# A change to a kernel

A Trainium2 kernel in raw Bass. Each change is traced through the code before it is run; then its result is given, and at the end why.

## The inputs

From the reference program:

~~~python
kernel_name = 'mk_flamingo_gated_d2_seqx_r4_0fda9f'
~~~

The reference program's inputs, by name, type and shape:

~~~text
x: float32 [16, 256, 256]
ctx_1024: float32 [16, 77, 256]
mask_BxS2_bf0: bool [16, 77]
g_xattn: float32 [2]
g_ffn: float32 [2]
L0_xattn_wq: float32 [256, 256]
L0_xattn_bq: float32 [256]
L0_xattn_wk: float32 [256, 256]
L0_xattn_bk: float32 [256]
L0_xattn_wv: float32 [256, 256]
L0_xattn_bv: float32 [256]
L0_xattn_wo: float32 [256, 256]
L0_xattn_bo: float32 [256]
L0_ffn_gate_w: float32 [8, 256]
L0_ffn_w1: float32 [8, 256, 256]
L0_ffn_b1: float32 [8, 256]
L0_ffn_w2: float32 [8, 256, 256]
L0_ffn_b2: float32 [8, 256]
L0_ffn_w3: float32 [8, 256, 256]
L0_ffn_b3: float32 [8, 256]
L0_ffn_sw1: float32 [512, 256]
L0_ffn_sw2: float32 [512, 256]
L0_ffn_sw3: float32 [256, 512]
L1_xattn_Wv: float32 [256, 256]
L1_xattn_Wk: float32 [256, 256]
L1_xattn_Wq: float32 [256, 256]
L1_xattn_Wo: float32 [256, 256]
L1_xattn_bo: float32 [256]
L1_ffn_wg: float32 [256, 16]
L1_ffn_bg: float32 [16]
L1_ffn_w1: float32 [16, 256, 64]
L1_ffn_b1: float32 [16, 64]
L1_ffn_w2: float32 [16, 64, 256]
L1_ffn_b2: float32 [16, 256]
L1_ffn_gamma: float32 [256]
L1_ffn_beta: float32 [256]
~~~

## The kernel

This version passes the check below. Parts that the changes do not touch are left out, as marked.

~~~python
from contextlib import ExitStack
import concourse.bass as bass
from concourse import mybir
ALU = mybir.AluOpType
ACT = mybir.ActivationFunctionType
F32 = mybir.dt.float32
BF16 = mybir.dt.bfloat16
F16 = mybir.dt.float16
F32R = mybir.dt.float32r
U8 = mybir.dt.uint8
AX = mybir.AxisListType
P = 128
B, S, D = 16, 256, 256
SK = 77
H, HD = 16, 16
KC = D // P
NT = B * S // P
TB = S // P
GT = 4
NG = NT // GT
GN = GT * P
HG = 4
V1 = HD + 1
E0, E1 = 8, 16
# ... lines 25 to 36 left out
def build(nc, a, out):
    ctx = ExitStack()
    with ctx:
        def sb(name, shape, dt=F32):
            return ctx.enter_context(nc.sbuf_tensor(name, shape, dt))
        def sem(name):
            return ctx.enter_context(nc.semaphore(name))
        X = sb("X", [P, NT, D])
# ... lines 45 to 49 left out
        ident = const(P)
# ... lines 51 to 62 left out
        tg = sb("tg", [P, 4])
# ... lines 64 to 80 left out
        R0 = {n: sb("r_" + n, [P, GT * E0]) for n in ("a", "b", "oh1", "oh2")}
        rm = sb("rm", [P, 5, NT])
        prob = sb("prob", [P, GT, E0])
        chosen = sb("chosen", [P, GT, E0])
        psp = sb("psp", [P, GT, 3 * E0], BF16)
        prs = sb("prs", [P, 2, GT * E0])
# ... lines 87 to 89 left out
        def tmp(stack, name, shape, dt=F32):
            return stack.enter_context(nc.sbuf_tensor(name, shape, dt))[(slice(None),) * len(shape)]
# ... lines 92 to 117 left out
        xn4 = tmp(ctx, "xn4", [P, GT, D])
        xT = tmp(ctx, "xT", [P, 2, KC, GN], F32R)
        with over() as f0:
            with over() as raw:
                w0_raw = tmp(raw, "w0_raw", [P, E0, 3, 2, KC * D])
                sw12_raw = tmp(raw, "sw12_raw", [P, 2, 2, KC * I0])
                sw3_raw = tmp(raw, "sw3_raw", [P, 2, I0 // P * D])
            w0 = tmp(f0, "w0", [P, E0, 3, 2, KC * D], F32R)
            sw12 = tmp(f0, "sw12", [P, 2, 2, KC * I0], F32R)
            sw3 = tmp(f0, "sw3", [P, 2, I0 // P * D], F32R)
            pb = tmp(f0, "pb", [P, 2, GN])
            x23 = tmp(f0, "x23", [P, KC, GN])
            sil, swf = pb, x23
            yT = tmp(f0, "yT", [P, KC, GN])
            mb = tmp(f0, "mb", [P, GN], BF16)
            with over() as shared:
                swi = tmp(shared, "swi", [P, 2, I0 // P, GN], F32R)
# ... lines 135 to 137 left out
        with over() as f1:
            with over() as raw:
                w1f_raw = tmp(raw, "w1f_raw", [P, 2, KC * E1 * F1])
                w2f_raw = tmp(raw, "w2f_raw", [P, 2, C1 * D])
            w1f = tmp(f1, "w1f", [P, 2, KC * E1 * F1], F32R)
            w2f = tmp(f1, "w2f", [P, 2, C1 * D], F32R)
# ... lines 144 to 147 left out
            xn4b = tmp(f1, "xn4b", [P, GT, D])
# ... lines 149 to 160 left out
            z = tmp(f1, "z", [P, GT, D])
            zs = tmp(f1, "zs", [P, 4, GT])
            zraw = tmp(f1, "zraw", [P, GT, 6])
            zmean = tmp(f1, "zmean", [P, GT])
            zrstd = tmp(f1, "zrstd", [P, GT])
        ps = ctx.enter_context(nc.psum_tensor("ps", [P, 8, 512], F32))
        L = {n: sem("ld_" + n) for n in ("const", "small", "x", "kv", "attn0", "shared", "feed0", "attn1", "ctx1", "feed1", "late")}
        Le = [sem(f"ld_expert{e}") for e in range(E0)]
        names = """prep cst tanh stc stat statc wsh wsl csh csl kps kcp kl vps vf vh vl vp vc vmk
            xn xnTps xnT xl qps q ql kbd sc mx sub ex ph pl ptps pt pv osum rec on oTps oT ol y res res2 bn
            stg chk fxn fxTps fxT fxf fxl lps rst rex sel0 pTps pTc gA gAs gB gG gGh gGl zps zcp
            pps pb mb ups u hf hh hl x3ps x3 x3m x2ps x23 acc yps0 fres fbn wh wl sh sl rws b2
            lgps lgc rst1 rex1 smps smc rt dps tk sel selT selg hps gelu mps hm hmh hml hmr yps z zbn zst zmn
            zpow zn zo out bsp msk""".split()
        s = {n: sem("s_" + n) for n in names}
        def wait(e, key, v):
            if isinstance(v, int) and v <= 0:
                return
            e.wait_ge(s[key], v)
# ... lines 180 to 185 left out
        def group_of(x, g):
            return x[:, g * GT:(g + 1) * GT, :] if isinstance(g, int) else x[:, bass.ds(g * GT, GT), :]
# ... lines 188 to 191 left out
        def _(sp):
            def ld(key, dst, src):
                sp.dma_start(dst, src).then_inc(L[key], 16)
# ... lines 195 to 204 left out
            ld("shared", sw12_raw[:, :, 1, :], a["sw12"])
            ld("shared", sw3_raw[:, 1, :], a["sw3"])
            for e in range(E0):
                sp.dma_start(w0_raw[:, e, :, 1, :], a["feed0"][:, e]).then_inc(Le[e], 16)
            wait(sp, "fres", NG)
# ... lines 210 to 212 left out
            ld("feed1", w1f_raw[:, 1, :], a["w1f"])
            ld("feed1", w2f_raw[:, 1, :], a["w2f"])
# ... lines 215 to 223 left out
            for g in range(NG):
                wait(sp, "zo", 2 * (g + 1))
                sp.dma_start(out[:, GT * g:GT * (g + 1), :], X[:, GT * g:GT * (g + 1), :]).then_inc(s["out"], 16)
            wait(sp, "out", 16 * NG)
        @block.gpsimd
        def _(pool):
# ... lines 230 to 237 left out
            def split(key, n, hi, lo, src):
                pool.tensor_copy(hi, src).then_inc(s[key], 1)
                wait(pool, key, n + 1)
                pool.tensor_tensor(lo, src, hi, ALU.subtract).then_inc(s[key], 1)
            def attention(l):
                base = NT * l
                for b in range(B):
                    heads = [Vb[:, k, b, :].rearrange("s (h d) -> s h d", h=H)[:, :, 0:HD] for k in (1, 2)]
                    wait(pool, "vl", B * l + b + 1)
                    split("vp", 2 * (B * l + b), heads[0], heads[1],
                          vr[:, b % 2, :].rearrange("s (h d) -> s h d", h=H))
                def halve(t, k):
                    for j in range(2):
# ... lines 251 to 256 left out
                        pool.tensor_tensor(Phl[k % 2][:, 1, hs, :], Pf[:, hs, :], Phl[k % 2][:, 0, hs, :],
                                           ALU.subtract).then_inc(s["pl"], 1)
# ... lines 259 to 266 left out
                with pool.Fori(4, NT - 4, 4) as t0:
# ... lines 268 to 271 left out
                    halve(NT - 4 + k, k)
                    bias(NT - 6 + k)
                bias(NT - 2)
# ... lines 275 to 283 stand in the diff
                        if e > 0:
                            wait(pool, "acc", 2 * n - 1 + hf)
# ... lines 286 to 307 stand in the diff
                wait(pool, "zst", 5 * g + 5)
                pool.tensor_tensor(zrstd, zs[:, 3, :], mhalf[:, 0:GT], ALU.pow).then_inc(s["zpow"], 1)
            wait(pool, "selT", 16 * B)
            feed1(0)
            with pool.Fori(1, NG) as g:
                feed1(g)
        @block.scalar
        def _(act):
            act.dma_start(X[:, 0:NT // 2, :], a["x"][:, 0:NT // 2, :]).then_inc(L["x"], 16)
            act.dma_start(X[:, NT // 2:NT, :], a["x"][:, NT // 2:NT, :]).then_inc(L["x"], 16)
            act.wait_ge(L["attn0"], 16)
            raw = wattn_raw[:, :, 1, :]
            act.mul(wattn[:, 0, 0, :], raw[:, 0], HD ** -0.5).then_inc(s["wsh"], 1)
            act.copy(wattn[:, 1:4, 0, :], raw[:, 1:4]).then_inc(s["wsh"], 1)
            act.wait_ge(L["kv"], 16)
            act.copy(ctxT[:, 0], ctx_raw[:, 1]).then_inc(s["csh"], 1)
            act.wait_ge(L["const"], 32)
            act.activation(tg[:, :], gates, ACT.Tanh).then_inc(s["tanh"], 1)
            def kv(l):
                if l == 1:
                    act.wait_ge(L["attn1"], 16)
                    act.copy(wattn[:, :, 0, :], wattn_raw[:, :, 1, :]).then_inc(s["wsh"], 1)
                    act.wait_ge(L["ctx1"], 16)
                    act.copy(ctxT[:, 0], ctx_raw[:, 1]).then_inc(s["csh"], 1)
                for oc in range(KC):
                    for n in range(3):
# ... lines 334 to 340 left out
                        else:
                            act.copy(kT[:, 0, oc, lo:hi], src).then_inc(s["kcp"], 1)
                for b in range(B):
# ... lines 344 to 348 left out
                    else:
                        wait(act, "vps", B * l + b + 1)
                        act.copy(dst, ps[0:SK, 2 + b % 2, 0:D].rearrange("s (h d) -> s h d", h=H)
                                 ).then_inc(s["vh"], 1)
            def xnT_copy(v):
                wait(act, "xnTps", v + 1)
                act.copy(xnT_a[:, 0], ps[:, 6, 0:D].rearrange("p (k t) -> p k t", k=KC)).then_inc(s["xnT"], 1)
# ... lines 356 to 367 left out
            def pt_copy(g, v):
                wait(act, "ptps", 4 * v + (g + 1))
                act.copy(PT[:, g].rearrange("s l h t -> s (l h t)"), ps[0:SK, 4 + g % 2, :].bitcast(F16)
                         ).then_inc(s["pt"], 1)
            def oT_copy(v):
                wait(act, "oTps", v + 1)
                act.copy(oT[:, 0], ps[:, 7, 0:D].rearrange("p (k t) -> p k t", k=KC)).then_inc(s["oT"], 1)
            def attention(l):
                base = NT * l
                def values(b, kb):
# ... lines 378 to 380 left out
                    act.copy(Vc[kb].rearrange("s h k d -> s k h d"), src.rearrange("s k (h d) -> s k h d", h=H)
                             ).then_inc(s["vc"], 1)
                def step(t, b=True, c=True, n=True, x=True, vb=None, kb=0):
                    v = t + base
                    if n:
                        xnT_copy(v + 1)
                    if b:
                        pt_copy(0, v + (-1))
                    if x:
                        exp(0, v)
                    if n:
                        q_copy(l, v + 1)
                    if b:
                        pt_copy(1, v + (-1))
                    if x:
                        exp(1, v)
                    if c:
                        oT_copy(v + (-2))
                    if b:
                        pt_copy(2, v + (-1))
                        pt_copy(3, v + (-1))
                    if vb is not None:
                        values(vb, kb)
# ... lines 404 to 411 left out
                def entry(k, b0):
                    return b0 + (k // TB + 1) if k % TB == TB - 1 else None
                for k in range(4):
                    step(k, b=k >= 1, c=k >= 2, vb=entry(k, 0), kb=(k // TB + 1) % 2)
                with act.Fori(2, (NT - 4) // TB, 2) as b0:
                    for k in range(4):
                        step(b0 * TB + k, vb=entry(k, b0), kb=(k // TB + 1) % 2)
                for t in range(NT - 4, NT + 2):
                    k = t % 4
                    step(t, b=t <= NT, n=t + 1 < NT, x=t < NT, kb=(k // TB + 1) % 2,
                         vb=entry(k, B - 2) if t < NT - 1 else None)
            def xT_copy(v, dst, first_bank=0):
# ... lines 424 to 432 stand in the diff
                    if ic < 4:
                        if ic == 0:
                            wait(act, "x23", 2 * E0 * g)
                        wait(act, "gA", 4 * g + ic + 1)
                        if ic >= 2:
                            wait(act, "gG", 4 * g + ic - 1)
                        act.activation(sil[:, ic % 2, :], bank(2 * (ic % 2)), ACT.Silu).then_inc(s["gAs"], 1)
                    if ic >= 1:
                        wait(act, "gG", 4 * g + ic)
                        act.copy(swi[:, 0, ic - 1, :], swf[:, (ic - 1) % 2, :]).then_inc(s["gGh"], 1)
                wait(act, "pTps", g + 1)
                act.copy(pT[:, :], ps[0:3 * E0, 6, 0:GN // 2].bitcast(BF16)).then_inc(s["pTc"], 1)
                for oc in range(KC):
                    if oc == 0:
                        wait(act, "yps0", g)
                    wait(act, "zps", 2 * g + oc + 1)
# ... lines 449 to 454 stand in the diff
                    elif e == 0:
                        wait(act, "gG", 4 * g + 4)
                    wait(act, "pps", n + 1)
                    act.copy(pb[:, e % 2, :], bank(6)).then_inc(s["pb"], 1)
                    wait(act, "x2ps", 2 * n)
                    for oc in range(KC):
                        wait(act, "u", 2 * n + oc + 1)
                        act.activation(u[:, oc, :], u[:, oc, :], ACT.Silu, bias=b1c[:, e, oc:oc + 1]
# ... lines 463 to 468 stand in the diff
                for c in range(C1):
                    m = g * C1 + c
                    wait(act, "hps", m + 1)
                    wait(act, "hm", m - 1)
                    act.activation(hgf[:, c % 2, :], bank(c % 2), ACT.Gelu, bias=b1f[:, c:c + 1]
                                   ).then_inc(s["gelu"], 1)
                    wait(act, "hm", m + 1)
# ... lines 476 to 484 stand in the diff
                xT_copy(g + NG, (xT, xTb)[k][:, 0], 2 * k)
            router1(0, 0)
            router1(1, 1)
            with act.Fori(2, NG, 2) as g:
# ... lines 489 to 492 left out
            for k in range(NT // 4):
                wait(act, "smps", k + 1)
                act.copy(smT[:, k * 512:(k + 1) * 512], ps[0:E1, 4 + k % 2, :]).then_inc(s["smc"], 1)
            feed1(0)
            with act.Fori(1, NG) as g:
                feed1(g)
        @block.vector
        def _(v):
            def stats(k):
# ... lines 502 to 508 left out
                link(v.tensor_tensor(st[:, 0, :], me, mo, ALU.subtract))
# ... lines 510 to 517 left out
            def context_lo(k):
                wait(v, "csh", k)
                v.tensor_tensor(ctxT[:, 1], ctx_raw[:, 1], ctxT[:, 0], ALU.subtract).then_inc(s["csl"], 1)
            raw = wattn_raw[:, :, 1, :]
            wait(v, "wsh", 1)
            v.scalar_tensor_tensor(wattn[:, 0, 1, :], raw[:, 0], HD ** -0.5, wattn[:, 0, 0, :],
                                   ALU.mult, ALU.subtract).then_inc(s["wsl"], 1)
            wait(v, "wsh", 2)
            v.tensor_tensor(wattn[:, 1:4, 1, :], raw[:, 1:4], wattn[:, 1:4, 0, :], ALU.subtract
                            ).then_inc(s["wsl"], 1)
            context_lo(1)
            v.wait_ge(L["const"], 32)
            v.wait_ge(L["small"], 16 * 5)
# ... lines 531 to 534 left out
            v.tensor_tensor(rw[:, 1, :], gates_raw, rw[:, 0, :], ALU.subtract).then_inc(s["rws"], 1)
            v.wait_ge(s["tanh"], 1)
            for r, g in ((1, 0), (2, 1), (3, 3), (4, 3)):
                v.tensor_scalar(rows[:, r, :], rows[:, r, :], tg[:, g:g + 1], None, ALU.mult).then_inc(s["msk"], 1)
            v.tensor_scalar(bqk[:, 0, :], bqk[:, 0, :], HD ** -0.5, None, ALU.mult).then_inc(s["msk"], 1)
            def kv(l):
                if l == 1:
                    wait(v, "wsh", 3)
                    v.tensor_tensor(wattn[:, :, 1, :], wattn_raw[:, :, 1, :], wattn[:, :, 0, :],
                                    ALU.subtract).then_inc(s["wsl"], 1)
                    context_lo(2)
                for oc in range(KC):
                    for n in range(3):
# ... lines 548 to 551 left out
                        if l == 0:
                            v.scalar_tensor_tensor(kT[:, 1, oc, lo:hi], src, bqk[:, 1, oc:oc + 1],
                                                   kT[:, 0, oc, lo:hi], ALU.add, ALU.subtract).then_inc(s["kl"], 1)
                        else:
                            v.tensor_tensor(kT[:, 1, oc, lo:hi], src, kT[:, 0, oc, lo:hi], ALU.subtract
# ... lines 557 to 559 left out
                def values_lo(b):
# ... lines 561 to 564 left out
                    if l == 0:
                        v.scalar_tensor_tensor(lo, heads(vf[:, b % 2, :]), keep[:, b:b + 1], hi, ALU.mult, ALU.subtract
                                               ).then_inc(s["vl"], 1)
                    else:
                        v.tensor_tensor(lo, heads(ps[0:SK, 2 + b % 2, 0:D]), hi, ALU.subtract).then_inc(s["vl"], 1)
# ... lines 570 to 589 left out
            def attention(l):
                base = NT * l
                def norm(t, k):
                    wait(v, "xnTps", t + (base - 1))
                    v.tensor_scalar(xn_a[:, k % 2, :], tile_of(X, t), col(mean, t), col(rstd, t),
                                    ALU.subtract, ALU.mult).then_inc(s["xn"], 1)
                def keys(b, kb):
                    kd = Kbd[kb].rearrange("p l c (j s) -> p l c j s", j=HG)
                    for j in range(HG):
                        i = v.tensor_scalar(kd[:, :, :, j, :], span(kT, b * SK, SK), headm[:, j:j + 1],
                                            None, ALU.mult)
                    i.then_inc(s["kbd"], 1)
# ... lines 602 to 606 left out
                def less(t, j):
# ... lines 608 to 610 left out
                    v.tensor_tensor(Pf[:, 8 * j:8 * j + 8, :].rearrange("p (g h) s -> p g h s", g=2), sc,
                                    mx.to_broadcast([P, 2, HG, SK]), ALU.subtract).then_inc(s["sub"], 1)
# ... lines 613 to 626 left out
                def o_lo(t):
                    wait(v, "oT", t + (base + 1))
                    v.tensor_tensor(oT[:, 1], ps[:, 7, 0:D].rearrange("p (k t) -> p k t", k=KC), oT[:, 0],
                                    ALU.subtract).then_inc(s["ol"], 1)
                def x_lo(t):
                    wait(v, "xnT", t + (base + 1))
                    v.tensor_tensor(xnT_a[:, 1], ps[:, 6, 0:D].rearrange("p (k t) -> p k t", k=KC), xnT_a[:, 0],
                                    ALU.subtract).then_inc(s["xl"], 1)
                def q_lo(t):
                    wait(v, "q", t + (base + 1))
                    if l == 0:
                        for oc in range(KC):
                            i = v.scalar_tensor_tensor(qT[:, 1, oc, :], ps[:, 6, D + oc * P:D + (oc + 1) * P],
                                                       bqk[:, 0, oc:oc + 1], qT[:, 0, oc, :], ALU.add, ALU.subtract)
                    else:
                        i = v.scalar_tensor_tensor(qT[:, 1].rearrange("p k t -> p (k t)"), ps[:, 6, D:2 * D],
                                                   HD ** -0.5, qT[:, 0].rearrange("p k t -> p (k t)"),
                                                   ALU.mult, ALU.subtract)
                    i.then_inc(s["ql"], 1)
                def residual(t):
                    wait(v, "y", t + (base + 1))
                    v.scalar_tensor_tensor(tile_of(X, t), ps[:, 7, 0:D], tg[:, l:l + 1], tile_of(X, t),
# ... lines 649 to 654 left out
                keys(0, 0)
                wait(v, "statc", 1 + 2 * l)
                norm(0, 0)
                norm(1, 1)
# ... lines 659 to 668 stand in the diff
                        less(t, 0)
                    if c:
                        out_sum(t + (-2), 1)
                        out_norm(t + (-2))
                    if x:
# ... lines 674 to 697 stand in the diff
                for k in range(GT):
                    t = g * GT + k
                    i = v.tensor_scalar(dst[:, k, :], tile_of(X, t), col(mean, t), col(rstd, t),
                                        ALU.subtract, ALU.mult)
                i.then_inc(s["fxn"], 1)
            def group_lo(n, dst=xT, first_bank=0):
                for kc in range(KC):
                    wait(v, "fxT", n + (kc + 1))
                    v.tensor_tensor(dst[:, 1, kc, :], bank(first_bank + kc), dst[:, 0, kc, :], ALU.subtract
                                    ).then_inc(s["fxl"], 1)
            def choose(R, T, E, src, bias, pr, code, sem_step, sem_exp, c0, x0, out_sel):
                def sh(x):
# ... lines 710 to 712 left out
                ra, rb = sh(R["a"]), sh(R["b"])
                oh1, oh2 = sh(R["oh1"]), sh(R["oh2"])
# ... lines 715 to 721 left out
                if bias is not None:
                    link(v.tensor_tensor(src, src, bias, ALU.add))
                link(v.tensor_reduce(rm[:, 0, 0:T], src, AX.X, ALU.max))
                link(v.tensor_tensor(ra, src, bcast(0), ALU.subtract))
# ... lines 726 to 736 left out
                link(v.tensor_tensor(rb, ra, bcast(4), ALU.is_equal))
                link(v.tensor_tensor(rb, rb, cb, ALU.mult))
                link(v.tensor_reduce(rm[:, 4, 0:T], rb, AX.X, ALU.max))
# ... lines 740 to 747 stand in the diff
                           RSTEPS * g, g + 1, chosen[:, :, :])
                assert c == RSTEPS
                v.tensor_tensor(prob[:, :, :], prob[:, :, :], chosen[:, :, :], ALU.mult).then_inc(s["rws"], 1)
# ... lines 751 to 756 left out
                r1 = prs[:, 0, :].rearrange("p (t e) -> p t e", t=GT)
                r2 = prs[:, 1, :].rearrange("p (t e) -> p t e", t=GT)
                for k, i in enumerate((lambda: v.tensor_copy(ph, pf), lambda: v.tensor_tensor(r1, pf, ph, ALU.subtract),
                                       lambda: v.tensor_copy(pm, r1), lambda: v.tensor_tensor(r2, r1, pm, ALU.subtract),
                                       lambda: v.tensor_copy(pl, r2))):
                    i().then_inc(s["sel0"], 1)
# ... lines 763 to 768 stand in the diff
                        v.tensor_tensor(swf[:, ic % 2, :], sil[:, ic % 2, :], bank(2 * (ic % 2) + 1), ALU.mult
                                        ).then_inc(s["gG"], 1)
                    if ic >= 1:
# ... lines 772 to 777 stand in the diff
                    wait(v, "hh", 2 * n)
                    if e == 0:
                        wait(v, "zps", 2 * g + 2)
                    wait(v, "hl", 2 * n)
                    for oc in range(KC):
                        wait(v, "ups", 2 * n + oc + 1)
                        v.tensor_tensor(u[:, oc, :], bank(oc), pb[:, e % 2, :], ALU.mult).then_inc(s["u"], 1)
                    wait(v, "x3m", 2 * n)
                    v.tensor_scalar(mb, pb[:, e % 2, :], 0.0, None, ALU.is_ge).then_inc(s["mb"], 1)
                    for oc in range(KC):
                        wait(v, "x3ps", 2 * n + oc + 1)
                        wait(v, "x23", 2 * n - 1 + oc) if not (isinstance(g, int) and g == 0 and e == 0) else None
                        v.tensor_tensor(x3[:, oc, :], bank(2 + oc), pb[:, e % 2, :], ALU.mult).then_inc(s["x3"], 1)
# ... lines 791 to 796 stand in the diff
                        v.scalar_tensor_tensor(x3[:, oc, :], x3[:, oc, :], b23c[:, 1, e, oc:oc + 1], mb,
                                               ALU.add, ALU.mult).then_inc(s["x3m"], 1)
                    for oc in range(KC):
                        wait(v, "x2ps", 2 * n + oc + 1)
                        wait(v, "acc", 2 * n - 1 + oc) if not (isinstance(g, int) and g == 0 and e == 0) else None
# ... lines 802 to 812 stand in the diff
                    t = g * GT + k
                    v.bn_stats(tile_of(bnraw, t), tile_of(X, t)).then_inc(s["fbn"], 1)
            v.wait_ge(L["x"], 32)
            v.bn_stats(bnraw[:, 0, :], X[:, 0, :]).then_inc(s["bn"], 1)
            with v.Fori(1, NT) as t:
                v.bn_stats(tile_of(bnraw, t), tile_of(X, t)).then_inc(s["bn"], 1)
            wait(v, "bn", NT)
            stats(1)
            attention(0)
            wait(v, "bn", 2 * NT)
# ... lines 823 to 832 stand in the diff
            wait(v, "bn", 3 * NT)
            stats(4)
            wait(v, "statc", 4)
            def router1(g, k):
                group_lo(KC * g + KC * NG, (xT, xTb)[k], 2 * k)
                wait(v, "lgps", g + 1)
                v.tensor_copy(span(lg, g * (GT * E1), GT * E1), ps[:, 6 + k, 0:GT * E1]).then_inc(s["lgc"], 1)
            group_norm(0, NG, xn4)
            group_norm(1, NG, xn4b)
            with v.Fori(0, NG // 2 - 1) as pair:
                for k in range(2):
                    group_norm(pair * 2 + (2 + k), pair * 2 + (NG + k + 1), (xn4, xn4b)[k])
                    router1(pair * 2 + k, k)
            router1(NG - 2, 0)
            router1(NG - 1, 1)
            wait(v, "lgc", NG)
# ... lines 849 to 853 left out
            group_norm(0, 2 * NG, xn4)
# ... lines 855 to 874 left out
            v.wait_ge(L["late"], 32)
            v.tensor_copy(b2s[:, 0, :], b2f).then_inc(s["b2"], 1)
            v.wait_ge(s["b2"], 1)
            v.tensor_tensor(b2r[:, 0, :], b2f, b2s[:, 0, :], ALU.subtract).then_inc(s["b2"], 1)
# ... lines 879 to 881 left out
            v.tensor_tensor(b2r[:, 1, :], b2r[:, 0, :], b2s[:, 1, :], ALU.subtract).then_inc(s["b2"], 1)
            v.wait_ge(s["b2"], 4)
            v.tensor_copy(b2s[:, 2, :], b2r[:, 1, :]).then_inc(s["b2"], 1)
            def feed1(g, next_norm=None):
                group_lo(KC * g + 2 * KC * NG)
                for c in range(C1):
# ... lines 888 to 894 left out
                    v.tensor_tensor(hm[:, c % 2, 1, :], hmf[:, c % 2, :], hm[:, c % 2, 0, :],
                                    ALU.subtract).then_inc(s["hml"], 1)
                wait(v, "yps", g + 1)
                v.tensor_tensor(z, xn4, ps[:, 4:8, 0:D], ALU.add).then_inc(s["z"], 1)
                wait(v, "z", g + 1)
                for k in range(GT):
# ... lines 901 to 907 left out
                link(v.tensor_tensor(zs[:, 0, :], me, mo, ALU.subtract), 1)
# ... lines 909 to 915 left out
                if next_norm is not None:
                    group_norm(next_norm, next_norm + 2 * NG, xn4)
                xg = group_of(X, g)
                v.tensor_tensor(xg, xg, rows[:, 4, :].unsqueeze(1).to_broadcast([P, GT, D]), ALU.add
# ... lines 920 to 922 left out
                for k in range(GT):
                    i = v.tensor_scalar(z[:, k, :], z[:, k, :], zmean[:, k:k + 1], zrstd[:, k:k + 1],
                                        ALU.subtract, ALU.mult)
                i.then_inc(s["zn"], 1)
                wait(v, "zn", 2 * g + 1)
                v.tensor_tensor(z, z, rows[:, 3, :].unsqueeze(1).to_broadcast([P, GT, D]), ALU.mult
                                ).then_inc(s["zn"], 1)
                wait(v, "zn", 2 * g + 2)
                v.tensor_tensor(xg, xg, z, ALU.add).then_inc(s["zo"], 1)
            feed1(0, 1)
            with v.Fori(1, NG - 1) as g:
                feed1(g, g + 1)
            feed1(NG - 1)
        @block.tensor
        def _(pe):
# ... lines 938 to 972 left out
            def attention(l):
                base = NT * l
                def turn(t, k):
                    wait(pe, "xn", t + (base + 1))
                    wait(pe, "ql", t + base)
                    for kc in range(KC):
                        i = pe.transpose(ps[:, 6, kc * P:(kc + 1) * P], xn_a[:, k % 2, kc * P:(kc + 1) * P], ident)
                    i.then_inc(s["xnTps"], 1)
# ... lines 981 to 987 left out
                def scores(t, k, b):
# ... lines 989 to 991 left out
                    for g in range(4):
                        c, r = g // 2, 64 * (g % 2)
                        dst = ps[:, g, 0:HG * SK]
                        i = product(dst, [(lambda i: qT[r:r + 64, i, c, :],
                                           lambda j: Kbd[(k // TB) % 2][r:r + 64, j, c, :])], mid=(l == 0))
# ... lines 997 to 1012 left out
                def weigh(t, k, b):
# ... lines 1014 to 1016 left out
                    for hh in range(H):
                        o, vc = (hh % 8) * 3 * V1, Vc[(k // TB) % 2]
# ... lines 1019 to 1024 left out
                def turn_out(t):
                    wait(pe, "on", t + (base + 1))
                    for kc in range(KC):
                        i = pe.transpose(ps[:, 7, kc * P:(kc + 1) * P], o_a[:, kc * P:(kc + 1) * P], ident)
# ... lines 1029 to 1034 left out
                wait(pe, "vmk", 4 if l == 0 else 7)
                wait(pe, "vp", 2 * B * (l + 1))
                wait(pe, "vl", B * (l + 1))
                wait(pe, "kl", 6 * (l + 1))
# ... lines 1039 to 1048 stand in the diff
                        turn_probs(t + (-1), k + 1, 0)
                    if n:
                        query(t + 1)
                    if w:
                        turn_probs(t + (-1), k + 1, 1)
                        turn_probs(t + (-1), k + 1, 2)
                    if c:
                        turn_out(t + (-2))
                    if w:
                        turn_probs(t + (-1), k + 1, 3)
                    if c:
                        project(t + (-2))
                for k in range(4):
                    step(k, k, k // TB, (k - 2) // TB, w=k >= 1, c=k >= 2)
                with pe.Fori(2, (NT - 4) // TB, 2) as b0:
                    for k in range(4):
                        step(b0 * TB + k, k, b0 + k // TB, b0 + (k - 2) // TB)
                for t in range(NT - 4, NT + 2):
                    step(t, t % 4, t // TB, (t - 2) // TB, n=t + 1 < NT, x=t < NT, w=t <= NT)
            def turn_group(n, src, first_bank):
                wait(pe, "fxn", n + 1)
                for kc in range(KC):
                    for k in range(GT):
                        i = pe.transpose(ps[:, first_bank + kc, k * P:(k + 1) * P], src[:, k, kc * P:(kc + 1) * P], ident)
                    i.then_inc(s["fxTps"], 1)
            def logits(bk, w, E, x):
                for k in range(GT):
                    i = product(ps[:, bk, k * E:(k + 1) * E],
# ... lines 1077 to 1090 stand in the diff
                    elif ic == 1:
                        wait(pe, "x3", 2 * E0 * g)
                    for half in range(2):
                        product(bank(2 * (ic % 2) + half),
# ... lines 1095 to 1100 stand in the diff
                for k in range(GT):
                    i = pe.transpose(pv[:, k * P:(k + 1) * P], psp[:, k, :], identb[:, :])
                i.then_inc(s["pTps"], 1)
# ... lines 1104 to 1110 stand in the diff
                    for oc in range(KC):
                        product(bank(oc), [(lambda i, kc=kc: cols(w0[:, e, 0, i, :], kc, oc),
# ... lines 1113 to 1121 stand in the diff
                            ).then_inc(s["zps"], 1)
                wait(pe, "pTc", g + 1)
                wait(pe, "gG", 4 * g + 4)
                up(0)
                for e in range(E0):
                    n = g * E0 + e
                    wait(pe, "x3", 2 * n)
                    for oc in range(KC):
                        product(bank(2 + oc), [(lambda i, kc=kc: cols(w0[:, e, 2, i, :], kc, oc),
                                                lambda j, kc=kc: xT[:, j, kc, :]) for kc in range(KC)]
# ... lines 1132 to 1137 stand in the diff
                        wait(pe, "zcp", 2 * g + 2)
                    for oc in range(KC):
# ... lines 1140 to 1156 stand in the diff
            def router1(g, k):
                wait(pe, "fxl", KC * g + (KC * NG - KC))
                turn_group(g + NG, (xn4, xn4b)[k], 2 * k)
                wait(pe, "fxl", KC * g + (KC * NG + KC))
                wait(pe, "lgc", g + (-1))
                logits(6 + k, wg, E1, (xT, xTb)[k]).then_inc(s["lgps"], 1)
            router1(0, 0)
            router1(1, 1)
            with pe.Fori(2, NG, 2) as g:
# ... lines 1166 to 1168 left out
            for k in range(NT // 4):
                wait(pe, "smc", k - 1)
                for j in range(4):
                    t = 4 * k + j
                    i = pe.transpose(ps[0:E1, 4 + k % 2, j * P:(j + 1) * P], R1["b"][:, t * E1:(t + 1) * E1], ident)
                i.then_inc(s["smps"], 1)
            wait(pe, "rt", 16 * B)
# ... lines 1176 to 1182 stand in the diff
            def feed1(g):
                turn_group(g + 2 * NG, xn4, 0)
                wait(pe, "fxl", KC * g + (2 * KC * NG + KC))
                wait(pe, "selg", g + 1)
                def hidden(c, m):
                    wait(pe, "gelu", m - 1)
                    product(bank(c % 2), [(lambda i, kc=kc: cols(w1f[:, i, :], kc, c, E1 * F1),
                                           lambda j, kc=kc: xT[:, j, kc, :]) for kc in range(KC)]
# ... lines 1191 to 1193 left out
                def down(c, m):
# ... lines 1195 to 1197 left out
                    for k in range(GT):
                        for i, j in PARTS:
                            r = pe.matmul(ps[:, 4 + k, 0:D], hm[:, c % 2, i, k * P:(k + 1) * P],
                                          w2f[:, j, c * D:(c + 1) * D], start=(c == 0 and (i, j) == PARTS[0]), stop=False)
# ... lines 1202 to 1208 left out
                for k in range(GT):
# ... lines 1210 to 1214 left out
            with pe.Fori(1, NG) as g:
                feed1(g)
def kernel(**inputs):
# ... lines 1218 to 1231 left out
    for l, ks in ((0, ("wq", "wk", "wv", "wo")), (1, ("Wq", "Wk", "Wv", "Wo"))):
        arrays[f"wattn{l}"] = np.ascontiguousarray(
            np.stack([chunks(n(f"L{l}_xattn_{k}").T).reshape(P, KC * D) for k in ks], axis=1))
# ... lines 1235 to 1237 left out
    w0 = np.stack([chunks(n(f"L0_ffn_{k}").transpose(2, 0, 1)).transpose(0, 2, 1, 3) for k in ("w1", "w2", "w3")],
                  axis=2)
    arrays["feed0"] = w0.reshape(P, E0, 3, KC * D)
    arrays["sw12"] = np.stack([chunks(n("L0_ffn_sw1").T), chunks(n("L0_ffn_sw2").T)], axis=1).reshape(P, 2, KC * I0)
    arrays["sw3"] = chunks(n("L0_ffn_sw3").T).reshape(P, -1)
    arrays["w1f"] = chunks(n("L1_ffn_w1").transpose(1, 0, 2).reshape(D, E1 * F1)).reshape(P, -1)
    arrays["w2f"] = chunks(n("L1_ffn_w2").reshape(E1 * F1, D)).reshape(P, -1)
# ... lines 1245 to 1272 left out
~~~

## The check

Each version is built for the chip and then run in the instruction-level simulator with its race detector on. The run must end, and the outputs must be finite and agree with the reference within bounds. A version can fail by a data race, a semaphore race, a deadlock, NaN or inf, wrong values, a read of memory that it has not written, or a refusal by the build. The simulator fills memory that was never written with NaN and refuses most reads of bytes that still belong to an earlier tile.

## Change 1, to the kernel above

~~~diff
--- before.py
+++ after.py
@@ -275,9 +275,11 @@
                 bias(NT - 1)
             attention(0)
             rsqrt(2)
-            def feed0(g):
+            def feed0(g, first=False):
                 for e in range(E0):
                     n = g * E0 + e
+                    if first and e + 2 < E0:
+                        expert_lo(e + 2)
                     for hf in range(2):
                         if e == 0 and hf == 0:
                             wait(pool, "zcp", 2 * g + 2)
@@ -286,22 +288,27 @@
                         wait(pool, "x23", 2 * n + hf + 1)
                         pool.tensor_tensor(yT[:, hf, :], yT[:, hf, :], x23[:, hf, :], ALU.add).then_inc(s["acc"], 1)
             def feed0_weights():
-                pool.wait_ge(L["shared"], 32)
-                split("sl", 0, sw12[:, :, 0, :], sw12[:, :, 1, :], sw12_raw[:, :, 1, :])
-                split("sl", 2, sw3[:, 0, :], sw3[:, 1, :], sw3_raw[:, 1, :])
-                for e in range(E0):
-                    pool.wait_ge(Le[e], 16)
-                    split("wl", 2 * e, w0[:, e, :, 0, :], w0[:, e, :, 1, :], w0_raw[:, e, :, 1, :])
+                wait(pool, "sh", 1)
+                pool.tensor_tensor(sw12[:, :, 1, :], sw12_raw[:, :, 1, :], sw12[:, :, 0, :], ALU.subtract
+                                   ).then_inc(s["sl"], 1)
+                wait(pool, "sh", 2)
+                pool.tensor_tensor(sw3[:, 1, :], sw3_raw[:, 1, :], sw3[:, 0, :], ALU.subtract).then_inc(s["sl"], 1)
+            def expert_lo(e):
+                wait(pool, "wh", e + 1)
+                pool.tensor_tensor(w0[:, e, :, 1, :], w0_raw[:, e, :, 1, :], w0[:, e, :, 0, :], ALU.subtract
+                                   ).then_inc(s["wl"], 1)
             feed0_weights()
-            feed0(0)
+            expert_lo(0)
+            expert_lo(1)
+            feed0(0, first=True)
             with pool.Fori(1, NG) as g:
                 feed0(g)
             rsqrt(3)
             attention(1)
             rsqrt(4)
             pool.wait_ge(L["feed1"], 32)
-            split("wl", 2 * E0, w1f[:, 0, :], w1f[:, 1, :], w1f_raw[:, 1, :])
-            split("wl", 2 * E0 + 2, w2f[:, 0, :], w2f[:, 1, :], w2f_raw[:, 1, :])
+            split("wl", E0, w1f[:, 0, :], w1f[:, 1, :], w1f_raw[:, 1, :])
+            split("wl", E0 + 2, w2f[:, 0, :], w2f[:, 1, :], w2f_raw[:, 1, :])
             def feed1(g):
                 wait(pool, "yps", g)
                 pool.tensor_copy(selg, span(selT.rearrange("e b s -> e (b s)"), g * GN, GN)).then_inc(s["selg"], 1)
@@ -424,9 +431,10 @@
                 for kc in range(KC):
                     wait(act, "fxTps", KC * v + (kc + 1))
                     act.copy(dst[:, kc, :], bank(first_bank + kc)).then_inc(s["fxT"], 1)
-            def feed0(g):
-                wait(act, "x2ps", 2 * E0 * g)
-                xT_copy(g, xT[:, 0])
+            def expert_hi(e):
+                act.wait_ge(Le[e], 16)
+                act.copy(w0[:, e, :, 0, :], w0_raw[:, e, :, 1, :]).then_inc(s["wh"], 1)
+            def feed0(g, first=False, last=False):
                 wait(act, "rst", RSTEPS * g + 2)
                 act.activation(R0["a"][:, :], R0["a"][:, :], ACT.Exp).then_inc(s["rex"], 1)
                 for ic in range(5):
@@ -449,6 +457,8 @@
                     act.copy(yT[:, oc, :], bank(4 + oc)).then_inc(s["zcp"], 1)
                 for e in range(E0):
                     n = g * E0 + e
+                    if first and e + 2 < E0:
+                        expert_hi(e + 2)
                     if e >= 2:
                         wait(act, "x3", 2 * n - 2)
                         wait(act, "mb", n - 1)
@@ -463,6 +473,9 @@
                                        ).then_inc(s["hf"], 1)
                         wait(act, "hf", 2 * n + oc + 1)
                         act.copy(h[:, 0, oc, :], u[:, oc, :]).then_inc(s["hh"], 1)
+                if not last:
+                    wait(act, "x3ps", 2 * E0 * g + 2 * E0)
+                    xT_copy(g + 1, xT[:, 0], 6)
             def feed1(g):
                 wait(act, "hps", C1 * g)
                 xT_copy(g + 2 * NG, xT[:, 0])
@@ -476,9 +489,16 @@
                     wait(act, "hmr", m - 1)
                     act.copy(hm[:, c % 2, 0, :], hmf[:, c % 2, :]).then_inc(s["hmh"], 1)
             attention(0)
-            feed0(0)
-            with act.Fori(1, NG) as g:
+            act.wait_ge(L["shared"], 32)
+            act.copy(sw12[:, :, 0, :], sw12_raw[:, :, 1, :]).then_inc(s["sh"], 1)
+            xT_copy(0, xT[:, 0], 6)
+            act.copy(sw3[:, 0, :], sw3_raw[:, 1, :]).then_inc(s["sh"], 1)
+            expert_hi(0)
+            expert_hi(1)
+            feed0(0, first=True)
+            with act.Fori(1, NG - 1) as g:
                 feed0(g)
+            feed0(NG - 1, last=True)
             attention(1)
             def router1(g, k):
                 wait(act, "lgps", g + (-1))
@@ -659,10 +679,10 @@
                 x_lo(0)
                 q_lo(0)
                 def step(t, k, b=None, n=True, c=True, x=True, m=True, nn=True):
+                    if n:
+                        x_lo(t + 1)
                     if x:
                         top(t)
-                    if n:
-                        x_lo(t + 1)
                     if c:
                         out_sum(t + (-2), 0)
                     if x:
@@ -674,24 +694,24 @@
                         less(t, 1)
                     if n:
                         q_lo(t + 1)
-                    if b is not None:
-                        keys(b, (k // TB + 1) % 2)
                     if c:
                         o_lo(t + (-2))
                         residual(t + (-2))
+                    if b is not None:
+                        keys(b, (k // TB + 1) % 2)
                     if nn:
                         norm(t + 2, k)
                     if m:
                         moments(t + (-3))
                 for k in range(4):
-                    step(k, k, b=k // TB + 1 if k % TB == TB - 1 else None, c=k >= 2, m=k >= 3)
+                    step(k, k, b=k // TB + 1 if k % TB == 0 else None, c=k >= 2, m=k >= 3)
                 with v.Fori(2, (NT - 4) // TB, 2) as b0:
                     for k in range(4):
-                        step(b0 * TB + k, k, b=b0 + (k // TB + 1) if k % TB == TB - 1 else None)
+                        step(b0 * TB + k, k, b=b0 + (k // TB + 1) if k % TB == 0 else None)
                 for t in range(NT - 4, NT + 2):
                     k = t % 4
                     b = t // TB + 1
-                    step(t, k, b=b if k % TB == TB - 1 and b < B else None, n=t + 1 < NT, x=t < NT, nn=t + 2 < NT)
+                    step(t, k, b=b if k % TB == 0 and b < B else None, n=t + 1 < NT, x=t < NT, nn=t + 2 < NT)
                 moments(NT - 1)
             def group_norm(g, done, dst):
                 wait(v, "fxTps", KC * done)
@@ -740,8 +760,7 @@
                 link(v.tensor_tensor(oh2, cb, bcast(4), ALU.is_equal))
                 link(v.tensor_tensor(out_sel, oh1, oh2, ALU.add))
                 return c
-            def feed0(g, next_norm=None):
-                group_lo(KC * g)
+            def feed0(g, next_norm=None, first=False):
                 wait(v, "lps", g + 1)
                 src = ps[:, 7, 0:GT * E0].rearrange("p (t e) -> p t e", t=GT)
                 c = choose(R0, GT, E0, src, None, prob[:, :, :], codes[:, 0, 0:E0], "rst", "rex",
@@ -763,6 +782,8 @@
                     v.wait_ge(s["sel0"], 5 * g + k + 1)
                 for ic in range(5):
                     if ic < 4:
+                        if ic == 0:
+                            wait(v, "acc", 2 * E0 * g)
                         wait(v, "gB", 4 * g + ic + 1)
                         wait(v, "gAs", 4 * g + ic + 1)
                         wait(v, "gGl", 4 * g + ic - 1)
@@ -772,6 +793,8 @@
                         wait(v, "gGh", 4 * g + ic)
                         v.tensor_tensor(swi[:, 1, ic - 1, :], swf[:, (ic - 1) % 2, :], swi[:, 0, ic - 1, :],
                                         ALU.subtract).then_inc(s["gGl"], 1)
+                if not first:
+                    residual0(g + (-1))
                 for e in range(E0):
                     n = g * E0 + e
                     wait(v, "pb", n + 1)
@@ -791,6 +814,8 @@
                         wait(v, "hh", 2 * n + oc + 1)
                         v.tensor_tensor(h[:, 1, oc, :], u[:, oc, :], h[:, 0, oc, :], ALU.subtract
                                         ).then_inc(s["hl"], 1)
+                    if e == E0 - 1 and next_norm is not None:
+                        group_lo(KC * g + KC, xT, 6)
                     wait(v, "mb", n + 1)
                     for oc in range(KC):
                         wait(v, "x3", 2 * n + oc + 1)
@@ -802,11 +827,12 @@
                         wait(v, "x3m", 2 * n + oc + 1)
                         v.scalar_tensor_tensor(x23[:, oc, :], bank(4 + oc), b23c[:, 0, e, oc:oc + 1], x3[:, oc, :],
                                                ALU.add, ALU.mult).then_inc(s["x23"], 1)
-                    if e == E0 - 2 and next_norm is not None:
+                    if e == E0 - 5 and next_norm is not None:
                         group_norm(next_norm, next_norm, xn4)
+            def residual0(g):
                 wait(v, "yps0", g + 1)
                 xg = group_of(X, g)
-                v.scalar_tensor_tensor(xg, ps[:, 0:2, :].rearrange("p b (t d) -> p (b t) d", t=2), tg[:, 2:3], xg,
+                v.scalar_tensor_tensor(xg, ps[:, 4:6, :].rearrange("p b (t d) -> p (b t) d", t=2), tg[:, 2:3], xg,
                                        ALU.mult, ALU.add).then_inc(s["fres"], 1)
                 wait(v, "fres", g + 1)
                 for k in range(GT):
@@ -823,10 +849,12 @@
             stats(2)
             wait(v, "statc", 2)
             group_norm(0, 0, xn4)
-            feed0(0, 1)
+            group_lo(0, xT, 6)
+            feed0(0, 1, first=True)
             with v.Fori(1, NG - 1) as g:
                 feed0(g, g + 1)
             feed0(NG - 1)
+            residual0(NG - 1)
             wait(v, "fbn", NT)
             stats(3)
             attention(1)
@@ -1039,10 +1067,10 @@
                 turn(0, 0)
                 query(0)
                 def step(t, k, b, bp, n=True, c=True, x=True, w=True):
+                    if n:
+                        turn(t + 1, k + 1)
                     if x:
                         scores(t, k, b)
-                    if n:
-                        turn(t + 1, k + 1)
                     if c:
                         weigh(t + (-2), (k + 2) % 4, bp)
                     if w:
@@ -1077,14 +1105,20 @@
                                 [(lambda i, kc=kc: x[:, i, kc, k * P:(k + 1) * P], lambda j, kc=kc: w[:, j, kc, :])
                                  for kc in range(KC)])
                 return i
-            def feed0(g, first=False):
+            def sum_back(g):
+                wait(pe, "acc", 2 * E0 * g + 2 * E0)
+                wait(pe, "x23", 2 * E0 * g + 2 * E0)
+                for k in range(GT):
+                    for oc in range(KC):
+                        i = pe.transpose(ps[:, 4 + k // 2, (k % 2) * D + oc * P:(k % 2) * D + (oc + 1) * P],
+                                         yT[:, oc, k * P:(k + 1) * P], ident)
+                i.then_inc(s["yps0"], 1)
+            def feed0(g, first=False, last=False):
                 wait(pe, "u", 2 * E0 * g)
-                wait(pe, "fres", g)
-                turn_group(g, xn4, 0)
                 wait(pe, "fxl", KC * g + KC)
                 logits(7, gatew, E0, xT).then_inc(s["lps"], 1)
                 if first:
-                    wait(pe, "sl", 2)
+                    wait(pe, "sl", 1)
                 for ic in range(4):
                     if ic >= 2:
                         wait(pe, "gG", 4 * g + ic - 1)
@@ -1095,6 +1129,8 @@
                                 [(lambda i, kc=kc: cols(sw12[:, half, i, :], kc, ic, I0),
                                   lambda j, kc=kc: xT[:, j, kc, :]) for kc in range(KC)]
                                 ).then_inc(s["gA" if half == 0 else "gB"], 1)
+                if not first:
+                    sum_back(g + (-1))
                 wait(pe, "sel0", 5 * g + 5)
                 wait(pe, "pb", E0 * g)
                 pv = ps[0:3 * E0, 6, 0:GN // 2].bitcast(BF16)
@@ -1104,7 +1140,7 @@
                 def up(e):
                     n = g * E0 + e
                     if first:
-                        wait(pe, "wl", 2 * e + 2)
+                        wait(pe, "wl", e + 1)
                     wait(pe, "pb", n)
                     pe.matmul(bank(6), selp[:, e, :], pT[:, :], start=True, stop=True).then_inc(s["pps"], 1)
                     wait(pe, "u", 2 * n)
@@ -1113,9 +1149,9 @@
                                             lambda j, kc=kc: xT[:, j, kc, :]) for kc in range(KC)]
                                 ).then_inc(s["ups"], 1)
                 if first:
-                    wait(pe, "sl", 4)
+                    wait(pe, "sl", 2)
                 wait(pe, "gGl", 4 * g + 4)
-                wait(pe, "x23", 2 * E0 * g)
+                wait(pe, "fres", g)
                 for oc in range(KC):
                     product(bank(4 + oc), [(lambda i, ic=ic: cols(sw3[:, i, :], ic, oc),
                                             lambda j, ic=ic: swi[:, j, ic, :]) for ic in range(4)]
@@ -1132,6 +1168,9 @@
                                 ).then_inc(s["x3ps"], 1)
                     if e + 1 < E0:
                         up(e + 1)
+                    elif not last:
+                        wait(pe, "pb", n + 1)
+                        turn_group(g + 1, xn4, 6)
                     wait(pe, "hl", 2 * n + 2)
                     wait(pe, "x23", 2 * n)
                     if e == 0:
@@ -1140,17 +1179,14 @@
                         product(bank(4 + oc), [(lambda i, kc=kc: cols(w0[:, e, 1, i, :], kc, oc),
                                                 lambda j, kc=kc: h[:, j, kc, :]) for kc in range(KC)]
                                 ).then_inc(s["x2ps"], 1)
-                wait(pe, "acc", 2 * E0 * g + 2 * E0)
-                for k in range(GT):
-                    for oc in range(KC):
-                        i = pe.transpose(ps[:, k // 2, (k % 2) * D + oc * P:(k % 2) * D + (oc + 1) * P],
-                                         yT[:, oc, k * P:(k + 1) * P], ident)
-                i.then_inc(s["yps0"], 1)
             attention(0)
             wait(pe, "rws", 2)
+            turn_group(0, xn4, 6)
             feed0(0, first=True)
-            with pe.Fori(1, NG) as g:
+            with pe.Fori(1, NG - 1) as g:
                 feed0(g)
+            feed0(NG - 1, last=True)
+            sum_back(NG - 1)
             wait(pe, "wsl", 3)
             wait(pe, "fres", NG)
             attention(1)
@@ -1176,7 +1212,7 @@
             for j in range(2):
                 i = pe.matmul(ps[:, 6, 0:S], same_e, route[:, j, :], start=(j == 0), stop=(j == 1))
             i.then_inc(s["dps"], 1)
-            wait(pe, "wl", 2 * E0 + 4)
+            wait(pe, "wl", E0 + 4)
             wait(pe, "b2", 5)
             pe.wait_ge(L["late"], 32)
             wait(pe, "tk", 1)
~~~

### Trace

1. The hunks in order.
 - Pool feed0 and weights: hi halves leave Pool. Lo subtractions wait on `sh`/`wh` and increment `sl`/`wl` once each. `expert_lo(e + 2)` sits in the first group. feed1 bases become E0.
 - Scalar: `expert_hi` increments `wh`. `xT_copy(g + 1, ..., 6)` ends each group except the last. The preamble converts sw12 and sw3 (`sh`).
 - Vector attention: `x_lo` precedes `top`. `keys` runs at even k and after `residual`.
 - Vector feed0: a wait on `acc` before swf, `residual0(g-1)` after the ic loop, `group_lo` inside e=7, `group_norm` at e=3, and a residual read from banks 4:6.
 - Tensor: `turn` before `scores`. `sum_back` writes banks 4 and 5. `turn_group(g + 1, xn4, 6)` runs at e=7. The waits on `fres` and `x23` move, and the wl/sl constants change.

2. Counts of the weight semaphores. `sh` reaches 2 and `wh` reaches 8, all from Scalar in queue order. `sl` ends at 2, and PE waits for 1 before sw12 and 2 before sw3. `wl` reaches 8 after expert_lo(7). `up(e)` waits e+1, so `up(0)` needs 1 and `up(7)` needs 8. Then `split("wl", E0, ...)` waits 9, the second split starts at 10 and waits 11, and the total is 12 = `E0 + 4`. The constants agree.

3. Do hi and raw race in place? Lo overwrites `w0_raw[:, e, :, 1, :]`, which Scalar reads for hi. The line `wait(pool, "wh", e + 1)` puts Pool after that read. PE reads hi only after `wl`, which follows `wh`. Raw bytes arrive under `act.wait_ge(Le[e], 16)` and `act.wait_ge(L["shared"], 32)`, full DMA counts, each before the read. Operands are SBUF to SBUF with F32R destinations, legal for both engines. The overlay of w0 on attention buffers depends on SP's wait in omitted lines 195 to 204. Scalar's writes come after those loads landed, so they inherit that ordering.

4. Can the interleaving of experts deadlock? At PE e=0, `up(1)` needs wl 2, issued before Pool's feed0. At PE e=1, `up(2)` needs wl 3, which is expert_lo(2) at Pool e=0 before any acc. It needs wh 3, from Scalar at e=0 before its `pps` wait. Scalar reaches that point after `zps` 2, which needs only sl 2. At PE e=6, `up(7)` needs expert_lo(7) at Pool e=5, behind acc of e=4, which needs x23 of e=4. PE has already issued that product. No cycle.

5. Attention reorder. NT=32, TB=2. PE step t issues `turn(t+1)`, needing xn base+t+2 (norm of step t-1; norm(1,1) for t=0) and ql base+t+1 (q_lo of step t-1, or the prologue). Vector's `x_lo(t+1)` needs Scalar's xnT_copy(v+1), first in its step. Neither needs scores(t), so putting them first closes no loop. Bank 6 is free for the turn, because ql covers q_lo(t), which follows x_lo(t) on Vector.

6. `keys` two slots earlier: is Kbd still being read? At t=4, b=3, kb=1. Kbd[1] was read by scores of t=2 and 3. Vector has by then executed `less(4, 1)`, reading scores of tile 4. The exact wait is in omitted lines, but q_lo(5) has also waited `q`, whose PE product follows scores(4) and hence scores(3); matmuls finish in program order. Batches: 1 at t=0, 2 at t=2, 3 and 4 in the first trip (b0=2), 13 and 14 in the last (b0=12), 15 at t=28. At t=30, b=16 is refused by `b < B`. That is 16 keys with the prologue, each before its first scores.

7. The first group's front. turn_group(0) waits fxn 1, which Vector increments after attention(0), whose reads of banks 6 and 7 are over. Scalar copies bank 6+kc after fxTps kc+1, and Vector reads it after fxT kc+1. The three engines are on one bank only in turn. `fxl` is 2, meeting `KC * g + KC` at g=0.

8. Steady state of banks 6 and 7. At PE e=7, x3 products finish issuing, then `wait(pe, "pb", n + 1)` shows that Scalar's last read of bank 6 is done. Bank 7 held the logits, and PE already passed `sel0` 5g+5, later than the choose reads. turn_group(g+1) needs fxn g+2, from group_norm at Vector e=3. That norm overwrites xn4 only after fxTps 2(g+1), which turn_group(g) supplied. For g=0 the value is 2.

9. Is xT overwritten under a reader? Its last reader in group g is the x3 product of e=7, since up(7) precedes it. Scalar waits `x3ps` 16g+16. Vector's lo write waits fxT 2(g+1)+kc+1, which follows that wait. For g=0 these are x3ps 16 and fxT 3, 4. The next logits wait fxl 2(g+1)+2, so bank 7 is past both evacuations, and pv in bank 6 comes later still. The last group skips all of it: `last` on PE and Scalar, `next_norm` None on Vector. Totals are 16 each of fxT, fxTps and fxl, matching the router bases.

10. Deadlock at e=7? Vector blocks in group_lo after issuing hl. Scalar's xT_copy comes after its hh of e=7, which needs only u. PE's turn_group needs pb and fxn, both earlier. The x2 product waits hl 2n+2, already given. The chain moves.

11. sum_back in banks 4 and 5. For g=1 PE waits acc 16 and x23 16: yT is final, and Vector's last read of both banks is over. Scalar's zcp reads ended before the first x2 product. Vector's `residual0(0)` waits yps0 1 and raises fres to 1. PE's sw3 product waits `fres` g=1 before rewriting banks 4 and 5. Scalar overwrites yT only after yps0 g and zps. The order on PE is ic products, sum_back, sel0. Vector does sel0 and the ic loop before residual0, so yps0 arrives independently. For g=0 the whole pair is skipped, and group 7 is closed by the tail calls, giving fres 8. No register value is negative: g-1 starts at 0.

12. swf aliases x23 and sil aliases pb. Previously the residual's yps0 wait covered Pool's last read of x23. That cover left with the move. The first swf write now has `wait(v, "acc", 2 * E0 * g)`, 16 at g=1, exactly Pool's total after group 0. For sil, Scalar's existing `x23` 16g wait follows Vector's reads of pb.

13. Early start of the next group on banks 0 to 3. The removed start waits on `fres` protected banks 0 and 1 from the old residual; these now hold only ups, covered by `u` 16g. Banks 2 and 3 have `x3` 16g at ic=1. If swi overlays u, h or x3 (lines 135 to 137 omitted), its first write follows gG 4g+1, hence PE products issued after the last x2 product of h. Writing u again waits `zps` 2g+2.

14. Tail. SP's next loads wait fres NG, which implies sum_back(7) and residual0(7). Scalar's kv(1) waits the attn1 load. Vector issues residual0(7) before `fbn` NT, and its bn_stats supply that count. `rsqrt(3)` follows.

15. Weighing: every moved block has its guard at the new place. The riskiest access is the write of swf over x23 at the head of a group, closed by the wait on `acc` 2*E0*g. Next is the xT overwrite, closed by `x3ps`. What remains rests on the omitted SP wait and overlay lines. The forecast is that the version passes.

Verdict before the run: it passes the check (chance of passing: 88 in 100).

### Result

The version passed the check.

## Why change 1 passed

A near version failed with a data race:

~~~text
RaceCondition: Single-core race (core 0)
WRITE(x23) without proper synchronization with prior op READ(x23) which is Pool instruction #227, but this WRITE is only synchronized with Pool instructions through #226.
Prior Instruction I-468 :  PL TensorTensor wait:S[s_x23]>=15 out=[dt.float32@yT_set:[[1024, 128], [1, 512]]] in=[dt.float32@yT_set:[[1024, 128], [1, 512]], dt.float32@x23_set:[[1024, 128], [1, 512]]] op=AluOpType.add  update:S[s_acc]++1
[cut]
~~~

From that version to this one:

~~~diff
--- before.py
+++ after.py
@@ -783,4 +783,6 @@
                 for ic in range(5):
                     if ic < 4:
+                        if ic == 0:
+                            wait(v, "acc", 2 * E0 * g)
                         wait(v, "gB", 4 * g + ic + 1)
                         wait(v, "gAs", 4 * g + ic + 1)
~~~

The place most easily broken is the head of a group, where Vector writes `swf`, which is `x23` (`sil, swf = pb, x23`). Before the change, the residual stood at the end of `feed0`. Its `wait(v, "yps0", g + 1)` followed PE's wait on `acc` for all 16 additions of the group, so Pool had finished reading `x23`.

The change moves that wait into `residual0(g + (-1))`, after the ic loop. Vector's last other wait on `acc` is `2 * n - 1 + oc`. At n=7, oc=1 that is 14, which covers Pool only through expert 6. The added `wait(v, "acc", 2 * E0 * g)` asks 16 at g=1 and restores the order.

The near version differs only by lacking that wait at `ic == 0`. Its message names a Pool `TensorTensor` that waits `s_x23` >= 15, reads `x23_set` and increments `s_acc`. 15 is `2 * n + hf + 1` at n=7, hf=0, the addition that takes `acc` from 14 to 15. "only synchronized with Pool instructions through #226" matches the 14. The writer is likely the ic=0 multiply into `swf[:, 0, :]`, since the message does not name it.

The rule comes from the code's alias and the message: a write must wait for another engine's earlier read.

The trace in hindsight. The forecast was right, and step 12 decided it: it names the alias, the cover that moved away and the value 16.

Four side remarks are false. Step 4: "which needs only sl 2"; `zps` at g=0 also needs `gGl` 4. Step 6: "`keys` two slots earlier"; with TB=2 the condition goes from odd k to even k for the same b, so each call comes one step earlier, and later within its step, after `residual`. Step 10: "which needs only u"; Scalar also waits `x2ps` 2n, which is 14 at n=7. Step 13: "these now hold only ups"; banks 0 and 1 also take the gA/gB products of ic 0 and 2, and ups is merely their last content before the next group. None changes the outcome.

Steps 3, 13 and 15 leaned on left-out overlay lines and SP waits; the pass settles those doubts for the checker, not for the chip.

To carry over. When a block is moved later across a loop head, list every buffer and alias that its waits covered. Then check that the first write to each in the next trip is still ordered after the last reader, by its own wait on that reader's count or by a wait already passed that covers it.
